# A change to a kernel

A Trainium2 kernel in raw Bass. Each change is traced through the code before it is run; then its result is given, and at the end why.

## The inputs

From the reference program:

~~~python
kernel_name = 'mk_flamingo_gated_d1_seqx_r4_667d55'
~~~

The reference program's inputs, by name, type and shape:

~~~text
x: float32 [8, 112, 256]
ctx_1024: float32 [8, 375, 256]
g_xattn: float32 [1]
g_ffn: float32 [1]
L0_xattn_Wq: float32 [256, 256]
L0_xattn_bq: float32 [256]
L0_xattn_Wk: float32 [256, 256]
L0_xattn_bk: float32 [256]
L0_xattn_Wv: float32 [256, 256]
L0_xattn_bv: float32 [256]
L0_xattn_Wo: float32 [256, 256]
L0_xattn_bo: float32 [256]
L0_ffn_gate_w: float32 [256, 8]
L0_ffn_gate_b: float32 [8]
L0_ffn_sw1: float32 [1, 256, 512]
L0_ffn_sb1: float32 [1, 512]
L0_ffn_sw2: float32 [1, 256, 256]
L0_ffn_sb2: float32 [1, 256]
L0_ffn_rw1: float32 [8, 256, 512]
L0_ffn_rb1: float32 [8, 512]
L0_ffn_rw2: float32 [8, 256, 256]
L0_ffn_rb2: float32 [8, 256]
~~~

## The kernel

This version passes the check below. Parts that the changes do not touch are left out, as marked.

~~~python
from contextlib import ExitStack
import concourse.bass as bass
from concourse import mybir
BF16 = mybir.dt.bfloat16
I32 = mybir.dt.int32
U32 = mybir.dt.uint32
F32 = mybir.dt.float32
F32R = mybir.dt.float32r
ALU = mybir.AluOpType
ACT = mybir.ActivationFunctionType
AX = mybir.AxisListType
B, S, D = 8, 112, 256
HEADS, HD = 16, 16
KC = D // 128
TOK = B * S
HALF = TOK // 2
G = 4
NG = HEADS // G
E = 9
ER = 8
F = 256
PIECES = 3
PW = 512
EPS = 1e-5
NEG = -1e30
LEAST = -3e38
PART = 128
TOP = 2
NT = TOP * TOK // PART + ER - 1
POOL_SUMS = (0, 3, 6)
XG = 4
NV = 4
def block_kernel(nc, x, ctxT, wqT, wkT, wvT, woT, bqk, bvo, gates, gate_w, gate_b, w_all, b_routed,
                 b1_shared, b2_shared, out):
    with ExitStack() as ctx:
        def sb(name, shape, dt=F32, scope=ctx):
            return scope.enter_context(nc.sbuf_tensor(name, shape, dt))
        def sem(name):
            return ctx.enter_context(nc.semaphore(name))
        x_sb = sb("x_sb", [S, B, D])
        w_hi = sb("w_hi", [128, E * PIECES * PW], F32R)
        w_lo = sb("w_lo", [128, E * PIECES * PW], F32R)
        ident = sb("ident", [128, 128])
        gate_cols = sb("gate_cols", [128, 2])
        tanh_gate = sb("tanh_gate", [128, 2])
        stats = sb("stats", [S, B, 6])
        meanvar = sb("meanvar", [S, B, 2])
        std = sb("std", [S, B])
# ... lines 49 to 65 left out
        sums = sb("sums", [S, HEADS], scope=att)
# ... lines 67 to 93 left out
        first = sb("first", [S, B])
        hot = sb("hot", [S, TOP, B, ER])
        both = sb("both", [S, 2 * B, ER], BF16)
        rank = sb("rank", [S, B, ER])
        before = sb("before", [S, S], BF16)
        ones_b = sb("ones_b", [S, 128], BF16)
        iota_j = sb("iota_j", [128, ER, 7])
# ... lines 101 to 143 left out
        gg = sb("gg", [128, 2, F])
        x_flat = x_sb[:, :, :].rearrange("p b d -> p (b d)")
        acc = x2n
        route = ctx.enter_context(ExitStack())
# ... lines 148 to 163 left out
        x_rows = nc.dram_tensor("x_rows", [TOK, D], F32, kind="Internal").ap()
        y_rows = nc.dram_tensor("y_rows", [TOP * TOK + NT * PART, D], F32, kind="Internal").ap()
        bank = [ctx.enter_context(nc.psum_tensor(f"bank{n}", [128, 512], F32)) for n in range(8)]
        def grid(t, p, n, w):
            return t[0:p, 0:n * w].rearrange("p (n w) -> p n w", n=n)
# ... lines 169 to 189 left out
        s_st2 = sem("meanvars_ready")
        s_st, s_stats, s_std, s_rstd, s_xh = (
            sem("stats_ready"), sem("meanvar_ready"), sem("std_ready"), sem("rstd_ready"), sem("xhat_ready"))
        s_xt, s_xts = sem("xhat_transposed"), sem("xhatT_ready")
# ... lines 194 to 200 left out
            sem("probs_ready"), sem("sums_ready"))
        s_pt, s_pts, s_pv = sem("probs_transposed"), sem("pT_ready"), sem("pv_done")
        s_rs, s_re, s_rt, s_rts = (
            sem("rsum_ready"), sem("rexp_ready"), sem("rsum_transposed"), sem("rT_ready"))
# ... lines 205 to 234 left out
        def head_rows(h):
            return slice(HD * (h % 8), HD * (h % 8) + HD)
        @block.sync
        def _(sp):
            def load_x(n):
                half = slice(n * B // 2, (n + 1) * B // 2)
                sp.dma_start(x_sb[:, half, :], x[:, half, :]).then_inc(s_x[n], 16)
            def load_ctx(n):
                half = slice(n * HALF, (n + 1) * HALF)
                sp.dma_start(ctxT_sb[:, :, half], ctxT[:, :, half]).then_inc(s_ctx[n], 16)
# ... lines 245 to 255 left out
            def load_keys(p, h):
                g = h // G
                sp.dma_start(k_diag[head_rows(h), g::2, h % G, bass.ds(p % 2 * 2, 2), :],
                             kT[head_rows(h), :, bass.ds(p * (2 * S), 2 * S)]).then_inc(s_kd[g], 16)
            def load_weights(e, j):
                sp.wait_ge(s_wlo, PIECES * (e - 1) + j + 1)
                sp.dma_start(raw[:, j, :], w_all[bass.ds(PIECES * e + j, 1)].rearrange("a p n -> (a p) n"))\
                    .then_inc(s_raw[j], 16)
            def load_ahead(p, first=False, more=True):
                for b in range(2):
                    for g in range(NG):
                        if g:
                            load_weights(2 * p + 1 + b, g - 1)
                        if more and b == 0:
                            for h in (2 * g, 2 * g + 1):
                                if h % G == 0:
                                    if not first:
                                        sp.wait_ge(s_sc, NG * (2 * p - 1) + h // G + 3)
                                    sp.wait_ge(s_kd[h // G], 16 * G * (p + 1))
                                load_keys(p + 1, h)
# ... lines 276 to 311 left out
        def _(pool):
# ... lines 313 to 321 left out
            def split(e, j):
                    at = bass.ds(PW * (PIECES * e + j), PW)
                    pool.wait_ge(s_whi, PIECES * e + j + 1)
                    nc.gpsimd.tensor_tensor(w_lo[:, at], raw[:, j, :], w_hi[:, at], ALU.subtract)\
                        .then_inc(s_wlo, 1)
            def shift(b, g):
                pool.wait_ge(s_mk, NG * b + g + 1)
                nc.gpsimd.tensor_tensor(sc_sb[:, g % 2, :, :], sc_sb[:, g % 2, :, :],
                                        rowmax[:, g % 2, :].unsqueeze(2).to_broadcast([S, G, S]), ALU.subtract)\
                    .then_inc(s_sh, 1)
# ... lines 332 to 353 left out
            nc.gpsimd.memset(both[:, 0:B, :], 0.0)
            nc.gpsimd.memset(before[:, :], 1.0)
            nc.gpsimd.memset(less[:, :, :], 1.0).then_inc(s_fc, 1)
            pool.wait_ge(s_fc, 3)
            nc.gpsimd.affine_select(out=before[:, :], in_=before[:, :], compare_op=ALU.is_gt, fill=0.0,
                                    base=0, pattern=[[1, S]], channel_multiplier=-1)
            nc.gpsimd.affine_select(out=less[:, :, :], in_=less[:, :, :], compare_op=ALU.is_gt, fill=0.0,
# ... lines 361 to 377 left out
            def gather(t):
                if t >= XG:
                    pool.wait_ge(s_xtp, t - XG + 1)
                nc.gpsimd.indirect_dma_start(
                    xg[:, t % XG, :], None, x_rows, bass.IndirectOffsetOnAxis(ap=tok_i[:, t:t + 1], axis=0),
                    bounds_check=TOK - 1).then_inc(s_xg[t % XG], 16)
            def scatter(t):
                pool.wait_ge(s_yo, t + 1)
                nc.gpsimd.indirect_dma_start(
                    y_rows, bass.IndirectOffsetOnAxis(ap=row_i[:, t:t + 1], axis=0), ye[:, t % 2, :], None,
                    bounds_check=TOP * TOK + NT * PART - 1).then_inc(s_yw[t % 2], 16)
            pool.wait_ge(s_idx, 1)
# ... lines 390 to 397 left out
            for n, b in enumerate(POOL_SUMS):
# ... lines 399 to 401 left out
                pool.wait_ge(s_psum, n + 1)
                nc.gpsimd.tensor_tensor(acc[:, b, :], acc[:, b, :], x_sb[:, b, :], ALU.add).then_inc(s_fin[b], 1)
        @block.tensor
        def _(pe):
            def keep_clock(n, ps=bank[7]):
                for _ in range(n):
                    nc.tensor.matmul(ps[:, 0:256], ident[:, :], ident[:, :].unsqueeze(1).to_broadcast([128, 2, 128]),
                                     start=True, stop=True)
            def project(ps, w, rhs, m, n):
                for k in range(KC):
                    last = nc.tensor.matmul(ps[:, 0:HALF], w[:, k, m * 128:(m + 1) * 128],
                                            rhs[:, k, n * HALF:(n + 1) * HALF], start=(k == 0), stop=(k == KC - 1))
                return last
            def keys(n):
                pe.wait_ge(s_ctx[n], 16)
                if n:
                    pe.wait_ge(s_xts, KC)
                for m in range(KC):
                    project(bank[2 * n + m], wk_sb, ctxT_sb, m, n).then_inc(s_k, 1)
            def turn_xhat(n):
                for b in range(4 * n, 4 * n + 4):
                    pe.wait_ge(s_xh, b + 1)
                    for k in range(KC):
                        mm = nc.tensor.transpose(bank[2 * n + 2 + k][:, (b % 4) * S:(b % 4 + 1) * S],
                                                 xhat[:, b, k * 128:(k + 1) * 128], ident[0:S, 0:S])
                mm.then_inc(s_xt, 1)
            def queries(n):
                pe.wait_ge(s_xts, KC * (n + 1))
                for m in range(KC):
                    if n:
                        pe.wait_ge(s_kt, KC + m + 1)
                    project(bank[4 - 2 * n + m], wq_sb, xhatT, m, 0).then_inc(s_q, 1)
            def values(p):
                if p >= 2:
                    pe.wait_ge(s_vs, p - 1)
                for b in (2 * p, 2 * p + 1):
                    for k in range(KC):
                        mm = nc.tensor.matmul(bank[6 + p % 2][0:S, (b % 2) * D:(b % 2 + 1) * D],
                                              ctxT_sb[:, k, b * S:(b + 1) * S], wv_sb[:, k, :],
                                              start=(k == 0), stop=(k == KC - 1))
                mm.then_inc(s_v, 1)
# ... lines 443 to 452 left out
            def scores(b, g, first):
                if g % 2 == 0:
                    pe.wait_ge(s_qn[g // 2], b + 1)
                pe.wait_ge(s_kd[g % 2], 16 * G * (b // 2 + 1))
                if not (first and g < 2):
                    pe.wait_ge(s_mk, NG * b + g - 1)
                nc.tensor.matmul(sc_ps[g % 2], q_now[:, g // 2, :],
                                 k_diag[:, g, :, bass.ds(b % 4, 1), :].rearrange("p h o s -> p h (o s)"),
                                 start=True, stop=True).then_inc(s_sc, 1)
            def turn(b, g, first):
                pe.wait_ge(s_ex, NG * b + g + 1)
                if not (first and g < 2):
                    pe.wait_ge(s_pts, NG * b + g - 1)
                for h in range(G):
                    mm = nc.tensor.transpose(pT_ps[g % 2][:, h, :], probs[:, g, h, :], ident[0:S, 0:S])
                mm.then_inc(s_pt, 1)
# ... lines 469 to 481 left out
            def turn_rsum(b, first):
                pe.wait_ge(s_re, b + 1)
                if not first:
                    pe.wait_ge(s_rts, b)
                for k in range(KC):
                    mm = nc.tensor.transpose(rT_ps[:, k, :],
                                             rexp[:, 8 * k:8 * k + 8, :].rearrange("p a d -> p (a d)"),
                                             ident[0:S, 0:S])
                mm.then_inc(s_rt, 1)
            def out_proj(b, first):
                pe.wait_ge(s_on, b + 1)
                if first:
                    pe.wait_ge(s_wo, 16)
                    pe.wait_ge(s_vs, B // 2)
                else:
                    pe.wait_ge(s_yb, b)
                for k in range(KC):
                    mm = nc.tensor.matmul(y_ps, oT_sb[:, k, :], wo_sb[:, k, :], start=(k == 0), stop=(k == KC - 1))
                mm.then_inc(s_y, 1)
            def attend(i, now=True, more=True, last=True, second=False, third=False):
                for g in range(NG):
                    if now and g:
                        scores(i, g, False)
                    if not now and g == 1:
                        keep_clock(4)
                    if last and g == 1:
                        out_proj(i - 2, third)
                    turn(i - 1, g, second)
                    if g:
                        pv(i - 1, g - 1, second)
                turn_rsum(i - 1, second)
                if more:
                    scores(i + 1, 0, False)
                pv(i - 1, NG - 1, second)
            pe.wait_ge(s_kt, KC)
            scores(0, 0, True)
# ... lines 518 to 527 left out
            scores(1, 0, False)
            attend(1, last=False, second=True)
            attend(2, third=True)
            with pe.Fori(3, B - 1) as i:
# ... lines 532 to 556 left out
            SHARED = (E - 1) * PIECES * PW
            def shared_up(n, between=None):
                pe.wait_ge(s_x2lo, 2 * (n + 1))
                for m in range(KC):
                    for half in range(2):
                        if between and m and half:
                            between()
                        if n == 0:
# ... lines 565 to 567 left out
                        for k in range(KC):
                            at = SHARED + k * PW + half * F + m * 128
                            terms = ((w_hi, x2T_hi), (w_hi, x2T_lo), (w_lo, x2T_hi))
                            for i, (w, xt) in enumerate(terms):
                                mm = nc.tensor.matmul(bank[2 * m + half][:, 0:HALF], w[:, at:at + 128],
                                                      xt[:, k, n * HALF:(n + 1) * HALF],
                                                      start=(k == 0 and i == 0), stop=(k == KC - 1 and i == 2))
                        mm.then_inc(s_us, 1)
            def count_pairs():
                pe.wait_ge(s_fc, 4)
                pe.wait_ge(s_hot, 1)
                for b in range(B):
                    mm = nc.tensor.matmul(cnt_ps, ones_b[:, :], both[:, B + b, :], start=(b == 0), stop=(b == B - 1))
                mm.then_inc(s_cnt, 1)
                nc.tensor.matmul(pos_ps, before[:, :], both[:, B:, :], start=True, stop=False)
                for back in range(1, B):
                    mm = nc.tensor.matmul(pos_ps, ones_b[:, 0:S], both[:, B - back:2 * B - back, :],
                                          start=False, stop=(back == B - 1))
                mm.then_inc(s_pos, 1)
# ... lines 587 to 589 left out
            def shared_down(n):
                pe.wait_ge(s_gsl, 2 * (n + 1))
                for p in (2 * n, 2 * n + 1):
                    if p == 3:
                        pe.wait_ge(s_idx, 1)
                    for b in (2 * p, 2 * p + 1):
                        ps = bank[4 + p][0:S, (b % 2) * D:(b % 2 + 1) * D]
                        t = slice(b * S, (b + 1) * S)
                        for k in range(KC):
                            at = SHARED + KC * PW + k * D
                            terms = ((gs_hi, w_hi), (gs_hi, w_lo), (gs_lo, w_hi))
                            for i, (g, w) in enumerate(terms):
                                mm = nc.tensor.matmul(ps, g[:, k, t], w[:, at:at + D],
                                                      start=(k == 0 and i == 0), stop=(k == KC - 1 and i == 2))
                    mm.then_inc(s_ys, 1)
            pe.wait_ge(s_slot, 1)
# ... lines 606 to 612 left out
            def split_product(ps, par, sel, parts_hi, parts_lo, col, width, bias_at):
                nc.tensor.matmul(ps, sel[:, par, :].to_broadcast([128, 128]), bias[:, bias_at:bias_at + width],
                                 start=True, stop=False)
                for k in range(KC):
                    rh = w_hi[:, bass.ds(col + k * width, width)]
                    rl = w_lo[:, bass.ds(col + k * width, width)]
                    nc.tensor.matmul(ps, parts_hi[:, par, k, :], rh, start=False, stop=False)
                    nc.tensor.matmul(ps, parts_hi[:, par, k, :], rl, start=False, stop=False)
                    mm = nc.tensor.matmul(ps, parts_lo[:, par, k, :], rh, start=False, stop=(k == KC - 1))
                return mm
            def turn_x(t, n, first):
                par = n % 2
                pe.wait_ge(s_xg[n], (t // XG + 1) * 16)
                if not first:
                    pe.wait_ge(s_xtl, t - 1)
                for k in range(KC):
                    mm = nc.tensor.transpose(xt_ps[par][:, k, :], xg[:, n, k * 128:(k + 1) * 128], ident[:, :])
                mm.then_inc(s_xtp, 1)
            def up(t, par, col, first):
                pe.wait_ge(s_xtl, t + 1)
                if not first:
                    pe.wait_ge(s_gg, t - 1)
                split_product(h_ps[par][:, :], par, sel_up, xT_hi, xT_lo, col, 2 * F, 0).then_inc(s_h, 1)
            def turn_g(t, par, first):
                pe.wait_ge(s_gg, t + 1)
                if not first:
                    pe.wait_ge(s_gtl, t - 1)
                for k in range(2):
                    mm = nc.tensor.transpose(gt_ps[par][:, k, :], gg[:, par, k * 128:(k + 1) * 128], ident[:, :])
                mm.then_inc(s_gt, 1)
            def down(t, par, col, first):
                pe.wait_ge(s_gtl, t + 1)
                if not first:
                    pe.wait_ge(s_yo, t - 1)
                split_product(ye_ps[par][:, 0:D], par, sel_down, gT_hi, gT_lo, col + 2 * PW, D, 2 * F).then_inc(s_ye, 1)
            def column(t):
                return pe.value_load(tile_col[0:1, bass.ds(t, 1)], min_val=0, max_val=(ER - 1) * PIECES * PW)
            def tile_step(t, n, at, first=False, second=False, third=False, more=True):
                par = n % 2
                if more:
                    turn_x(t + 1, (n + 1) % XG, first)
                up(t, par, at[n] if n in at else column(t), first or second)
                if more and n + 1 < XG:
                    at[n + 1] = column(t + 1)
                if second:
                    pe.wait_ge(s_yse, B // 2)
                if not first:
                    turn_g(t - 1, 1 - par, second or third)
                if not (first or second):
                    down(t - 2, par, at[n - 2] if n - 2 in at else column(t - 2), third)
            keep_clock(3, bank[1])
# ... lines 664 to 668 left out
            tile_step(0, 0, at, first=True)
            tile_step(1, 1, at, second=True)
            tile_step(2, 2, at, third=True)
            tile_step(3, 3, at)
# ... lines 673 to 682 left out
        def _(act):
# ... lines 684 to 686 left out
            def root(lo, hi, nth):
                act.wait_ge(s_stats, nth)
                nc.scalar.activation(std[:, lo:hi], std[:, lo:hi], ACT.Sqrt).then_inc(s_std, 1)
            root(0, B // 2, 1)
            act.wait_ge(s_bqk, 16)
            def take_keys(n):
                for m in range(KC):
                    act.wait_ge(s_k, 2 * n + m + 1)
                    nc.scalar.activation(kT[:, m, n * HALF:(n + 1) * HALF], bank[2 * n + m][:, 0:HALF], ACT.Identity,
                                         bias=bqk_sb[:, 1, m:m + 1]).then_inc(s_kt, 1)
            def take_xhatT(n):
                act.wait_ge(s_xt, n + 1)
                if n:
                    act.wait_ge(s_q, KC)
                for k in range(KC):
                    nc.scalar.activation(xhatT[:, k, :], bank[2 * n + 2 + k][:, 0:HALF],
                                         ACT.Copy).then_inc(s_xts, 1)
            def take_queries(b, k, first=False):
                if not first:
                    act.wait_ge(s_sc, NG * (b - 1) + 2 * k + 2)
                nc.scalar.activation(q_now[:, k, :], qT[:, k, bass.ds(b * S, S)], ACT.Copy).then_inc(s_qn[k], 1)
            def take_qT(n):
                for m in range(KC):
                    if n == 0 and m:
                        act.wait_ge(s_qt, 1)
                        take_queries(0, 0, first=True)
                    act.wait_ge(s_q, 2 * n + m + 1)
                    nc.scalar.activation(qT[:, m, n * HALF:(n + 1) * HALF], bank[4 - 2 * n + m][:, 0:HALF],
                                         ACT.Identity, bias=bqk_sb[:, 0, m:m + 1]).then_inc(s_qt, 1)
            def take_values(b):
                for par in range(2):
                    ins = nc.scalar.activation(
                        v_pad[:, :, par, par, :],
                        v_sb[:, bass.ds(b, 1), :].rearrange("p o (a q d) -> p (o a) q d", q=2, d=HD)[:, :, par, :],
                        ACT.Copy)
                ins.then_inc(s_vp, 1)
            def exps(b, g, first):
                act.wait_ge(s_sh, NG * b + g + 1)
                if not first:
                    act.wait_ge(s_pt, NG * (b - 1) + g + 1)
                    act.wait_ge(s_sum, NG * (b - 1) + g + 1)
                nc.scalar.activation(probs[:, g, :, :], sc_sb[:, g % 2, :, :], ACT.Exp, scale=HD ** -0.5)\
                    .then_inc(s_ex, 1)
            def take_pT(b, g, first):
                act.wait_ge(s_pt, NG * b + g + 1)
                if not (first and g < 2):
                    act.wait_ge(s_pv, NG * b + g - 1)
                nc.scalar.activation(pT_sb[:, g % 2, :, :], pT_ps[g % 2], ACT.Copy).then_inc(s_pts, 1)
            def round_weights(e, j):
                act.wait_ge(s_raw[j], 16 * (e + 1))
                nc.scalar.activation(w_hi[:, bass.ds(PW * (PIECES * e + j), PW)], raw[:, j, :], ACT.Copy)\
                    .then_inc(s_whi, 1)
            def take_rT(b, first):
                act.wait_ge(s_rt, b + 1)
                if not first:
                    act.wait_ge(s_on, b)
                nc.scalar.activation(rT_sb[:, :, :], rT_ps, ACT.Copy).then_inc(s_rts, 1)
            def attend(i, now=True, before=True, more=True, first=False, second=False):
                for g in range(NG):
                    if before:
                        take_pT(i - 1, g, second)
                    if g == NG - 1 and before:
                        take_rT(i - 1, second)
                    if g == 0 and before:
                        exps(i - 1, NG - 1, second)
                    if g and now:
                        exps(i, g - 1, first)
                    if g >= 2 and more:
                        take_queries(i + 1, g - 2)
                    if g < PIECES:
                        round_weights(i, g)
                if before:
                    act.wait_ge(s_pv, NG * i)
                if now:
                    take_values(i)
            take_keys(0)
            root(B // 2, B, 2)
            take_xhatT(0)
            act.wait_ge(s_gates, 16)
            nc.scalar.activation(tanh_gate[:, :], gate_cols[:, :], ACT.Tanh).then_inc(s_tg, 1)
            take_qT(0)
            act.wait_ge(s_qt, KC)
            take_queries(0, 1, first=True)
            take_keys(1)
            take_xhatT(1)
            exps(0, 0, True)
            round_weights(0, 0)
            exps(0, 1, True)
            round_weights(0, 1)
            take_queries(1, 0)
            take_qT(1)
            exps(0, 2, True)
            round_weights(0, 2)
            take_queries(1, 1)
            act.wait_ge(s_vs, B // 2)
            act.wait_ge(s_const, 5)
            act.wait_ge(s_qt, 2 * KC)
            take_values(0)
            attend(1, second=True)
            with act.Fori(2, B - 1) as i:
                attend(i)
            attend(B - 1, more=False)
            attend(B, now=False, more=False)
            nc.scalar.preload_act_table(ACT.Sqrt)
            root(0, B, 3)
            nc.scalar.preload_act_table(ACT.Exp)
            for n in range(2):
                act.wait_ge(s_x2t, n + 1)
                for k in range(KC):
                    src, at = bank[2 * n + k][:, 0:HALF], slice(n * HALF, (n + 1) * HALF)
                    nc.scalar.activation(x2T[:, k, at], src, ACT.Copy).then_inc(s_x2t32, 1)
            act.wait_ge(s_gl, 32)
            for n in range(2):
                for k in range(KC):
                    src, at = bank[2 * n + k][:, 0:HALF], slice(n * HALF, (n + 1) * HALF)
                    nc.scalar.activation(x2T_hi[:, k, at], src, ACT.Copy).then_inc(s_x2hi, 1)
                act.wait_ge(s_lgt, n + 1)
                nc.scalar.activation(lgT[:, n * HALF:(n + 1) * HALF], bank[4 + n][0:ER, 0:HALF], ACT.Identity,
                                     bias=gb_sb[:, :]).then_inc(s_lgts, 1)
            act.wait_ge(s_b, 48)
            nc.scalar.activation(b1s_half[:, :], b1s[:, 0:KC], ACT.Copy, scale=0.5).then_inc(s_tha, 1)
            act.wait_ge(s_gexp, 1)
            nc.scalar.activation(pg[:, :, :], pg[:, :, :], ACT.Exp).then_inc(s_gexp, 1)
            act.wait_ge(s_tha, 1)
            def shared_parts(t):
                m, a, b, u = t % 2, a_sh[t % 2], b_sh[t % 2], u_sh[t % 2]
                act.wait_ge(s_us, 2 * t + 1)
                if t == 1:
                    act.wait_ge(s_xr, 32)
                if t >= 2:
                    act.wait_ge(s_gs, t - 1)
                nc.scalar.activation(b, bank[2 * m][:, 0:HALF], ACT.Tanh, bias=b1s_half[:, m:m + 1],
                                     scale=0.5).then_inc(s_tha, 1)
                nc.scalar.activation(a, bank[2 * m][:, 0:HALF], ACT.Identity, bias=b1s_half[:, m:m + 1],
                                     scale=0.5)
                act.wait_ge(s_tha, t + 2)
                nc.scalar.activation(u, b, ACT.Copy, bias=1.0).then_inc(s_aa, 1)
                act.wait_ge(s_us, 2 * t + 2)
                act.wait_ge(s_aa, t + 1)
                nc.scalar.activation(b, bank[2 * m + 1][:, 0:HALF], ACT.Identity,
                                     bias=b1s[:, KC + m:KC + m + 1]).then_inc(s_bb, 1)
            def shared_high(t):
                m, at = t % 2, slice(t // 2 * HALF, (t // 2 + 1) * HALF)
                act.wait_ge(s_gs, t + 1)
                nc.scalar.activation(gs_hi[:, m, at], g_sh[:, m, at], ACT.Copy).then_inc(s_gsh, 1)
            shared_parts(0)
            for t in range(1, 4):
                shared_parts(t)
                shared_high(t - 1)
            shared_high(3)
            def take_x(t, par, first):
                act.wait_ge(s_xtp, t + 1)
                if not first:
                    act.wait_ge(s_h, t - 1)
                nc.scalar.activation(xT_hi[:, par, :, :], xt_ps[par], ACT.Copy).then_inc(s_xth, 1)
            def tanh_a(t, par, first):
                act.wait_ge(s_h, t + 1)
                if not first:
                    act.wait_ge(s_ug, t - 1)
                nc.scalar.activation(th[:, par, :], h_ps[par][:, 0:F], ACT.Tanh, scale=0.5).then_inc(s_th, 1)
            def take_g(t, par, first):
                act.wait_ge(s_gt, t + 1)
                if not first:
                    act.wait_ge(s_ye, t - 1)
                nc.scalar.activation(gT_hi[:, par, :, :], gt_ps[par], ACT.Copy).then_inc(s_gth, 1)
            def weigh(t, par, first):
                act.wait_ge(s_ye, t + 1)
                if not first:
                    act.wait_ge(s_yw[par], (t // 2) * 16)
                nc.scalar.activation(ye[:, par, :], ye_ps[par][:, 0:D], ACT.Copy, scale=slot_w[:, bass.ds(t, 1)])\
                    .then_inc(s_yo, 1)
            def tile_step(t, par, first=False, second=False, third=False, fourth=False, more=True, now=True):
                if now:
                    if more:
                        take_x(t + 1, 1 - par, first)
                    tanh_a(t, par, first or second)
                if not first:
                    take_g(t - 1, 1 - par, second or third)
                if not (first or second):
                    weigh(t - 2, par, third or fourth)
            act.wait_ge(s_idx, 1)
            act.wait_ge(s_sw, 1)
            act.wait_ge(s_bias, 32)
            take_x(0, 0, True)
            tile_step(0, 0, first=True)
            tile_step(1, 1, second=True)
            tile_step(2, 0, third=True)
            tile_step(3, 1, fourth=True)
            with act.Fori(4, NT - 1, 2) as t:
                tile_step(t, 0)
                tile_step(t + 1, 1)
            tile_step(NT - 1, 0, more=False)
            tile_step(NT, 1, now=False)
            weigh(NT - 1, 0, False)
        @block.vector
        def _(dve):
            def norm(src, dst, lo, hi, nth, before):
                for b in range(lo, hi):
                    dve.wait_ge(s_st, before + b - lo + 1)
                    nc.vector.bn_aggr(meanvar[:, b, :], stats[:, b, :]).then_inc(s_st2, 1)
                dve.wait_ge(s_st2, before + hi - lo)
                nc.vector.tensor_scalar(std[:, lo:hi], meanvar[:, lo:hi, 1], EPS, None, ALU.add).then_inc(s_stats, 1)
                dve.wait_ge(s_std, nth)
                nc.vector.reciprocal(rstd[:, lo:hi], std[:, lo:hi]).then_inc(s_rstd, 1)
                dve.wait_ge(s_rstd, nth)
                for b in range(lo, hi):
                    nc.vector.tensor_scalar(dst[:, b, :], src[:, b, :], meanvar[:, b, 0:1], rstd[:, b:b + 1],
                                            ALU.subtract, ALU.mult).then_inc(s_xh, 1)
            for n in range(2):
                lo, hi = n * B // 2, (n + 1) * B // 2
                dve.wait_ge(s_x[n], 16)
                for b in range(lo, hi):
                    nc.vector.bn_stats(stats[:, b, :], x_sb[:, b, :]).then_inc(s_st, 1)
                norm(x_sb, xhat, lo, hi, n + 1, lo)
            dve.wait_ge(s_bvo, 16)
            dve.wait_ge(s_xt, 1)
            def add_bv(p):
                dve.wait_ge(s_v, p + 1)
                nc.vector.tensor_tensor(v_sb[:, 2 * p:2 * p + 2, :], grid(bank[6 + p % 2], S, 2, D),
                                        bvo_sb[:, 0:1, :].to_broadcast([S, 2, D]), ALU.add).then_inc(s_vs, 1)
            def mask_scores(g):
                for h in range(G):
                    ins = nc.vector.tensor_tensor_reduce(
                        out=sc_sb[:, g % 2, h, :], in0=sc_ps[g % 2][:, h, :], in1=mask[:, :], scale=1.0,
                        scalar=LEAST, op0=ALU.add, op1=ALU.max, accum_out=rowmax[:, g % 2, h:h + 1])
                ins.then_inc(s_mk, 1)
            def sum_probs(b, g):
                dve.wait_ge(s_ex, NG * b + g + 1)
                nc.vector.tensor_reduce(sums[:, G * g:G * g + G], probs[:, g, :, :], AX.X, ALU.add)\
                    .then_inc(s_sum, 1)
            def recip_sums(b, first):
                dve.wait_ge(s_sum, NG * (b + 1))
                nc.vector.reciprocal(rsum[:, :], sums[:, :]).then_inc(s_rs, 1)
                dve.wait_ge(s_rs, b + 1)
                if not first:
                    dve.wait_ge(s_rt, b)
                nc.vector.tensor_copy(rexp[:, :, :], rsum[:, :].unsqueeze(2).to_broadcast([S, HEADS, HD]))\
                    .then_inc(s_re, 1)
            def norm_outputs(b, first):
                dve.wait_ge(s_rts, b + 1)
                dve.wait_ge(s_pv, NG * (b + 1))
                if not first:
                    dve.wait_ge(s_y, b)
                nc.vector.tensor_tensor(oT_sb[:, :, :], oT_ps, rT_sb[:, :, :], ALU.mult).then_inc(s_on, 1)
            def residual(b):
                at = bass.ds(b, 1)
                dve.wait_ge(s_y, b + 1)
                nc.vector.tensor_tensor(y_sb[:, :], y_ps, bvo_sb[:, 1, :], ALU.add).then_inc(s_yb, 1)
                dve.wait_ge(s_yb, b + 1)
                xb = x_sb[:, at, :].rearrange("p o d -> p (o d)")
                nc.vector.scalar_tensor_tensor(out=xb, in0=y_sb[:, :], scalar=tanh_gate[0:S, 0:1], in1=xb,
                                               op0=ALU.mult, op1=ALU.add).then_inc(s_x2, 1)
                dve.wait_ge(s_x2, b + 1)
                nc.vector.bn_stats(stats[:, at, :].rearrange("p o d -> p (o d)"), xb).then_inc(s_st, 1)
            def attend(i, now=True, before=True, last=True, first=False, second=False):
                for g in range(NG):
                    if now:
                        dve.wait_ge(s_sc, NG * i + g + 1)
                    if now and g >= 2:
                        sum_probs(i, g - 2)
                    elif before and g < 2:
                        sum_probs(i - 1, g + 2)
                    if now:
                        mask_scores(g)
                    if g == 1 and before:
                        recip_sums(i - 1, second)
                    if g == 2 and last:
                        residual(i - 2)
                if before:
                    norm_outputs(i - 1, second)
            dve.wait_ge(s_tg, 1)
            dve.wait_ge(s_const, 4)
            add_bv(0)
            add_bv(1)
            for g in range(NG):
                dve.wait_ge(s_sc, g + 1)
                if g >= 2:
                    sum_probs(0, g - 2)
                mask_scores(g)
            add_bv(2)
            add_bv(3)
            attend(1, last=False, second=True)
            with dve.Fori(2, B) as i:
                attend(i)
            attend(B, now=False)
            residual(B - 1)
            norm(x_sb, x2n, 0, B, 3, B)
            dve.wait_ge(s_b, 48)
            nc.vector.tensor_copy(b_hi[:, :], b_raw[:, :]).then_inc(s_brow, 1)
            dve.wait_ge(s_brow, 1)
            nc.vector.tensor_tensor(b_lo[:, :], b_raw[:, :], b_hi[:, :], ALU.subtract).then_inc(s_brow, 1)
            steps = [0]
            def step(ins):
                steps[0] += 1
                ins.then_inc(s_chain, 1)
                dve.wait_ge(s_chain, steps[0])
            def over_e(t):
                return t.unsqueeze(2).to_broadcast([S, B, ER])
            dve.wait_ge(s_fc, 4)
            step(nc.vector.tensor_scalar(late[:, 0:1], row8[:, :], ER - 0.5, -float(ER), ALU.is_ge, ALU.mult))
            step(nc.vector.tensor_tensor(row8[:, :], row8[:, :], late[:, 0:1], ALU.add))
            dve.wait_ge(s_lg, 1)
            step(nc.vector.tensor_reduce(gsum[:, :], lg_ps, AX.X, ALU.max))
            nc.vector.tensor_tensor(pg[:, :, :], lg_ps, over_e(gsum[:, :]), ALU.subtract).then_inc(s_gexp, 1)
            dve.wait_ge(s_gexp, 2)
            step(nc.vector.scalar_tensor_tensor(out=eq[:, :, :], in0=pg[:, :, :], scalar=1.0, in1=rank[:, :, :],
                                                op0=ALU.is_equal, op1=ALU.mult))
            step(nc.vector.tensor_reduce(first[:, :], eq[:, :, :], AX.X, ALU.min))
            step(nc.vector.tensor_tensor(hot[:, 0, :, :], eq[:, :, :], over_e(first[:, :]), ALU.is_equal))
            step(nc.vector.scalar_tensor_tensor(out=pg2[:, :, :], in0=hot[:, 0, :, :], scalar=-4.0,
                                                in1=pg[:, :, :], op0=ALU.mult, op1=ALU.add))
            step(nc.vector.tensor_reduce(top[:, 1, :], pg2[:, :, :], AX.X, ALU.max))
            step(nc.vector.tensor_tensor(eq[:, :, :], pg2[:, :, :], over_e(top[:, 1, :]), ALU.is_equal))
            step(nc.vector.tensor_tensor(eq[:, :, :], eq[:, :, :], rank[:, :, :], ALU.mult))
            step(nc.vector.tensor_reduce(first[:, :], eq[:, :, :], AX.X, ALU.min))
            step(nc.vector.tensor_tensor(hot[:, 1, :, :], eq[:, :, :], over_e(first[:, :]), ALU.is_equal))
            nc.vector.tensor_tensor(both[:, B:, :], hot[:, 0, :, :], hot[:, 1, :, :], ALU.add).then_inc(s_hot, 1)
            step(nc.vector.tensor_reduce(gsum[:, :], pg[:, :, :], AX.X, ALU.add))
            step(nc.vector.reciprocal(top[:, 0, :], gsum[:, :]))
            step(nc.vector.tensor_tensor(top[:, 1, :], top[:, 1, :], top[:, 0, :], ALU.mult))
            KB = TOP * B
            top16 = top[:, :, :].rearrange("p k b -> p (k b)")
            step(nc.vector.tensor_copy(top_hi[:, :], top16))
            nc.vector.tensor_copy(vals[:, :, 2], top_hi[:, :].bitcast(F32))
            nc.vector.tensor_tensor(vals[:, :, 3], top16, top_hi[:, :].bitcast(F32), ALU.subtract)
            def shared_low(t):
                m, at = t % 2, slice(t // 2 * HALF, (t // 2 + 1) * HALF)
                dve.wait_ge(s_gsh, t + 1)
                nc.vector.tensor_tensor(gs_lo[:, m, at], g_sh[:, m, at], gs_hi[:, m, at], ALU.subtract)\
                    .then_inc(s_gsl, 1)
            dve.wait_ge(s_cnt, 1)
            step(nc.vector.tensor_tensor(cnt_gt[:, :, :], iota_j[:, :, :],
                                         cnt_ps.unsqueeze(2).to_broadcast([128, ER, 7]), ALU.is_lt))
            step(nc.vector.tensor_reduce(tiles[:, :], cnt_gt[:, :, :], AX.X, ALU.add))
            step(nc.vector.tensor_tensor(t_less[:, :, :], less[:, :, :],
                                         tiles[:, :].unsqueeze(1).to_broadcast([128, ER, ER]), ALU.mult))
            step(nc.vector.tensor_reduce(tile0[:, :], t_less[:, :, :], AX.X, ALU.add))
            dve.wait_ge(s_pos, 1)
            step(nc.vector.scalar_tensor_tensor(out=slots[:, :, :],
                                                in0=tile0[0:S, :].unsqueeze(1).to_broadcast([S, B, ER]),
                                                scalar=float(PART), in1=pos_ps, op0=ALU.mult, op1=ALU.add))
            for k in range(TOP):
                last = nc.vector.tensor_tensor(slot_e[:, k, :, :], hot[:, k, :, :], slots[:, :, :], ALU.mult)
            step(last)
            nc.vector.tensor_reduce(slot[:, :], slot_e[:, :, :, :].rearrange("p k b e -> p (k b) e"), AX.X, ALU.add)\
                .then_inc(s_slot, 1)
            dve.wait_ge(s_slot, 1)
            step(nc.vector.tensor_scalar(slot_ti[:, :], slot[:, :], PART / 2 - 0.5, 1.0 / PART, ALU.subtract, ALU.mult))
            step(nc.vector.tensor_copy(slot_t[:, :], slot_ti[:, :]))
            step(nc.vector.scalar_tensor_tensor(out=slot_p[:, :], in0=slot_t[:, :], scalar=-float(PART),
                                                in1=slot[:, :], op0=ALU.mult, op1=ALU.add))
            step(nc.vector.tensor_tensor(eq_t[:, :, :], iota_tok[:, :].unsqueeze(1).to_broadcast([S, KB, NT]),
                                         slot_t[:, :].unsqueeze(2).to_broadcast([S, KB, NT]), ALU.is_equal))
            nc.vector.tensor_tensor(tile_val[:, :, :, :], eq_t[:, :, :].unsqueeze(2).to_broadcast([S, KB, NV, NT]),
                                    vals[:, :, :].unsqueeze(3).to_broadcast([S, KB, NV, NT]), ALU.mult).then_inc(s_tv, 1)
            shared_low(0)
            shared_low(1)
            nc.vector.tensor_tensor(slot_hot[:, :, :], iota_p[:, :].unsqueeze(1).to_broadcast([S, KB, PART]),
                                    slot_p[:, :].unsqueeze(2).to_broadcast([S, KB, PART]), ALU.is_equal).then_inc(s_tv, 1)
            step(nc.vector.tensor_tensor(t_ge[:, :, :], iota_t[:, :, :],
                                         tile0[:, :].unsqueeze(1).to_broadcast([128, NT, ER]), ALU.is_ge))
            step(nc.vector.tensor_reduce(tile_e[:, :], t_ge[:, :, :], AX.X, ALU.add))
            step(nc.vector.tensor_scalar(tile_e[:, :], tile_e[:, :], -1.0, None, ALU.add))
            nc.vector.tensor_scalar(tile_col[0:1, 0:NT], tile_e[0:1, :], float(PIECES * PW), None, ALU.mult).then_inc(s_te, 1)
            nc.vector.tensor_scalar(e_hot[:, 0:NT], tile_e[:, :], row8[:, 0:1], None, ALU.is_equal).then_inc(s_te, 1)
            shared_low(2)
            shared_low(3)
            dve.wait_ge(s_map, 1)
            step(nc.vector.tensor_copy(smap[:, :, :], map_ps))
            nc.vector.tensor_scalar(late[:, :], smap[:, 1, :], TOK - 0.5, -float(TOK), ALU.is_ge, ALU.mult)
            step(nc.vector.scalar_tensor_tensor(out=empty[:, :], in0=smap[:, 0, :], scalar=1.0, in1=dump[:, :],
                                                op0=ALU.subtract, op1=ALU.mult))
            nc.vector.tensor_tensor(tok_i[:, 0:NT], late[:, :], smap[:, 1, :], ALU.add)
            nc.vector.tensor_tensor(row_i[:, 0:NT], empty[:, :], smap[:, 1, :], ALU.add).then_inc(s_idx, 1)
            step(nc.vector.tensor_tensor(slot_w[:, 0:NT], smap[:, 2, :], smap[:, 3, :], ALU.add))
            nc.vector.tensor_scalar(slot_w[:, 0:NT], slot_w[:, 0:NT], tanh_gate[:, 1:2], None, ALU.mult)\
                .then_inc(s_sw, 1)
            dve.wait_ge(s_xr, 32)
            for p in range(B // 2):
                dve.wait_ge(s_ys, p + 1)
                nc.vector.tensor_tensor(acc[:, 2 * p:2 * p + 2, :], grid(bank[4 + p], S, 2, D),
                                        b2s[:, :].unsqueeze(1).to_broadcast([S, 2, D]), ALU.add).then_inc(s_yse, 1)
            dve.wait_ge(s_yse, B // 2)
            def add_shared(b):
                at = bass.ds(b * D, D)
                nc.vector.scalar_tensor_tensor(out=x_flat[:, at], in0=x2n_all[0:S, at], scalar=tanh_gate[0:S, 1:2],
                                               in1=x_flat[:, at], op0=ALU.mult, op1=ALU.add).then_inc(s_xs, 1)
            def take_x(t, par, first):
                if not first:
                    dve.wait_ge(s_h, t - 1)
                nc.vector.tensor_copy(sel_up[:, par, :], e_hot[:, bass.ds(t, 1)])
                dve.wait_ge(s_xth, t + 1)
                nc.vector.tensor_tensor(xT_lo[:, par, :, :], xt_ps[par], xT_hi[:, par, :, :], ALU.subtract)\
                    .then_inc(s_xtl, 1)
            def gate(t, par, first):
                dve.wait_ge(s_th, t + 1)
                nc.vector.scalar_tensor_tensor(out=ug[:, par, :], in0=th[:, par, :], scalar=1.0,
                                               in1=h_ps[par][:, 0:F], op0=ALU.add, op1=ALU.mult).then_inc(s_ug, 1)
                dve.wait_ge(s_ug, t + 1)
                if not first:
                    dve.wait_ge(s_gt, t - 1)
                nc.vector.scalar_tensor_tensor(out=gg[:, par, :], in0=ug[:, par, :], scalar=0.5,
                                               in1=h_ps[par][:, F:2 * F], op0=ALU.mult, op1=ALU.mult).then_inc(s_gg, 1)
            def take_g(t, par, first=False):
                if not first:
                    dve.wait_ge(s_ye, t - 1)
                nc.vector.tensor_copy(sel_down[:, par, :], e_hot[:, bass.ds(t, 1)])
                dve.wait_ge(s_gth, t + 1)
                nc.vector.tensor_tensor(gT_lo[:, par, :, :], gt_ps[par], gT_hi[:, par, :, :], ALU.subtract)\
                    .then_inc(s_gtl, 1)
            def tile_step(t, par, first=False, second=False, third=False, more=True):
                if more:
                    take_x(t + 1, 1 - par, first)
                gate(t, par, first or second)
                if not first:
                    take_g(t - 1, 1 - par, second or third)
            dve.wait_ge(s_bias, 32)
            take_x(0, 0, True)
            tile_step(0, 0, first=True)
            tile_step(1, 1, second=True)
            tile_step(2, 0, third=True)
            tile_step(3, 1)
            assert (NT - 5) // 2 == B
            with dve.Fori(4, NT - 1, 2) as t:
                tile_step(t, 0)
                tile_step(t + 1, 1)
                add_shared(t // 2 - 2)
            tile_step(NT - 1, 0, more=False)
            take_g(NT - 1, 0)
            dve.wait_ge(s_xs, B)
            for n, b in enumerate(b for b in range(B) if b not in POOL_SUMS):
                dve.wait_ge(s_yback[b], 16)
                nc.vector.tensor_tensor(acc[:, b, :], y_back[:, 0, b, :], y_back[:, 1, b, :], ALU.add)\
                    .then_inc(s_rsum, 1)
                dve.wait_ge(s_rsum, n + 1)
                nc.vector.tensor_tensor(acc[:, b, :], acc[:, b, :], x_sb[:, b, :], ALU.add).then_inc(s_fin[b], 1)
def kernel(**inputs):
    import numpy as np
    import concourse.bacc as bacc
    from concourse.bass_utils import run_bass_kernel_spmd
    def rows(a):
        return np.ascontiguousarray(a.reshape(KC, 128, -1).transpose(1, 0, 2))
    a = {k: np.asarray(v) for k, v in inputs.items()}
    w1 = np.concatenate([a["L0_ffn_rw1"], a["L0_ffn_sw1"]])
    w2 = np.concatenate([a["L0_ffn_rw2"], a["L0_ffn_sw2"]])
    w1 = w1.reshape(E, KC, 128, 2 * F)
    w2 = w2.reshape(E, 1, KC, 128, D).transpose(0, 1, 3, 2, 4).reshape(E, 1, 128, KC * D)
    ctx = a["ctx_1024"][:, :S, :].transpose(2, 0, 1).reshape(D, TOK)
    arrays = {
        "x": np.ascontiguousarray(a["x"].transpose(1, 0, 2)),
        "ctxT": rows(ctx),
        "wqT": rows(a["L0_xattn_Wq"].T), "wkT": rows(a["L0_xattn_Wk"].T),
        "wvT": rows(a["L0_xattn_Wv"].T), "woT": rows(a["L0_xattn_Wo"].T),
        "bqk": np.ascontiguousarray(np.stack([a["L0_xattn_bq"], a["L0_xattn_bk"]]).reshape(2, KC, 128).transpose(2, 0, 1)),
        "bvo": np.stack([a["L0_xattn_bv"], a["L0_xattn_bo"]]),
        "gates": np.concatenate([a["g_xattn"], a["g_ffn"]]),
        "gate_w": rows(a["L0_ffn_gate_w"]),
        "gate_b": a["L0_ffn_gate_b"].reshape(ER, 1),
        "w_all": np.ascontiguousarray(np.concatenate([w1, w2], axis=1).reshape(E * PIECES, 128, PW)),
        "b_routed": np.ascontiguousarray(np.concatenate([a["L0_ffn_rb1"], a["L0_ffn_rb2"]], axis=1)),
        "b1_shared": np.ascontiguousarray(a["L0_ffn_sb1"].reshape(2 * KC, 128).T),
        "b2_shared": a["L0_ffn_sb2"].reshape(D),
    }
    nc = bacc.Bacc("TRN2", target_bir_lowering=False, num_devices=1)
    aps = [nc.dram_tensor(f"in_{n}", v.shape, F32, kind="ExternalInput").ap() for n, v in arrays.items()]
    out = nc.dram_tensor("out", (B, S, D), F32, kind="ExternalOutput").ap()
    block_kernel(nc, *aps, out)
    r = run_bass_kernel_spmd(nc, [{f"in_{n}": v for n, v in arrays.items()}], core_ids=[0])
    return r.results[0]["out"]
~~~

## The check

Each version is built for the chip and then run in the instruction-level simulator with its race detector on. The run must end, and the outputs must be finite and agree with the reference within bounds. A version can fail by a data race, a semaphore race, a deadlock, NaN or inf, wrong values, a read of memory that it has not written, or a refusal by the build. The simulator fills memory that was never written with NaN and refuses most reads of bytes that still belong to an earlier tile. The race detector takes semaphore waits and drains, with what follows from them, as order. Queue order serves between TensorE's matmuls and transposes, except in the row-tile case below; on another engine it does not order a compute instruction's write after an earlier compute instruction's read, whatever the distance. It also counts as data races, when nothing orders them, two engines on one PSUM bank and 32-partition quadrant, reads included; two matmuls from different row tiles of one tiling mode into one bank and quadrant; and two Pool instructions in which different Q7 cores both read or both write the same 16 partitions, the cores being counted from each operand's start partition. A wait on an engine's compute instruction covers its earlier compute instructions. Most reads of SBUF or PSUM bytes last written under another tensor's name are refused, padding included.

## Change 1, to the kernel above

~~~diff
--- before.py
+++ after.py
@@ -917,6 +917,7 @@
             def recip_sums(b, first):
                 dve.wait_ge(s_sum, NG * (b + 1))
                 nc.vector.reciprocal(rsum[:, :], sums[:, :]).then_inc(s_rs, 1)
+            def spread_sums(b, first):
                 dve.wait_ge(s_rs, b + 1)
                 if not first:
                     dve.wait_ge(s_rt, b)
@@ -928,16 +929,19 @@
                 if not first:
                     dve.wait_ge(s_y, b)
                 nc.vector.tensor_tensor(oT_sb[:, :, :], oT_ps, rT_sb[:, :, :], ALU.mult).then_inc(s_on, 1)
-            def residual(b):
-                at = bass.ds(b, 1)
+            def add_bo(b):
                 dve.wait_ge(s_y, b + 1)
                 nc.vector.tensor_tensor(y_sb[:, :], y_ps, bvo_sb[:, 1, :], ALU.add).then_inc(s_yb, 1)
+            def residual(b):
                 dve.wait_ge(s_yb, b + 1)
-                xb = x_sb[:, at, :].rearrange("p o d -> p (o d)")
+                xb = x_sb[:, bass.ds(b, 1), :].rearrange("p o d -> p (o d)")
                 nc.vector.scalar_tensor_tensor(out=xb, in0=y_sb[:, :], scalar=tanh_gate[0:S, 0:1], in1=xb,
                                                op0=ALU.mult, op1=ALU.add).then_inc(s_x2, 1)
+            def take_stats(b):
+                at = bass.ds(b, 1)
                 dve.wait_ge(s_x2, b + 1)
-                nc.vector.bn_stats(stats[:, at, :].rearrange("p o d -> p (o d)"), xb).then_inc(s_st, 1)
+                nc.vector.bn_stats(stats[:, at, :].rearrange("p o d -> p (o d)"),
+                                   x_sb[:, at, :].rearrange("p o d -> p (o d)")).then_inc(s_st, 1)
             def attend(i, now=True, before=True, last=True, first=False, second=False):
                 for g in range(NG):
                     if now:
@@ -946,14 +950,20 @@
                         sum_probs(i, g - 2)
                     elif before and g < 2:
                         sum_probs(i - 1, g + 2)
+                    if g == 2 and before:
+                        spread_sums(i - 1, second)
                     if now:
                         mask_scores(g)
                     if g == 1 and before:
                         recip_sums(i - 1, second)
                     if g == 2 and last:
+                        add_bo(i - 2)
+                    if g == 3 and last:
                         residual(i - 2)
                 if before:
                     norm_outputs(i - 1, second)
+                if last:
+                    take_stats(i - 2)
             dve.wait_ge(s_tg, 1)
             dve.wait_ge(s_const, 4)
             add_bv(0)
@@ -969,7 +979,9 @@
             with dve.Fori(2, B) as i:
                 attend(i)
             attend(B, now=False)
+            add_bo(B - 1)
             residual(B - 1)
+            take_stats(B - 1)
             norm(x_sb, x2n, 0, B, 3, B)
             dve.wait_ge(s_b, 48)
             nc.vector.tensor_copy(b_hi[:, :], b_raw[:, :]).then_inc(s_brow, 1)
~~~

### Trace

1. The diff, hunk by hunk.
- `recip_sums` is cut in two. It keeps the wait on `s_sum` and the reciprocal into `rsum`. The waits on `s_rs` and `s_rt` and the copy into `rexp` move to `spread_sums(b, first)`.
- `residual` is cut into three: `add_bo` (wait `s_y`, write `y_sb`, inc `s_yb`), `residual` (wait `s_yb`, update `x_sb`, inc `s_x2`), `take_stats` (wait `s_x2`, `bn_stats` into `stats`, inc `s_st`).
- `attend` on Vector: `spread_sums(i-1)` goes at g == 2 before `mask_scores(2)`; `add_bo(i-2)` at the end of g == 2; `residual(i-2)` at the end of g == 3; `take_stats(i-2)` after `norm_outputs(i-1)`.
- The tail calls the three pieces for B-1 in order.

2. Names. `recip_sums` still has `b` and `first`. `spread_sums` reads `b`, `first`, `rexp`, `rsum`, all in scope. `take_stats` defines its own `at` and rebuilds the `x_sb` view, since `xb` is now local to `residual`. `residual` uses `bass.ds(b, 1)` inline. No name is left undefined, and operands have the shapes they had before.

3. New Vector order for trip i:
- g=0: wait `s_sc` ≥ 4i+1, `sum_probs(i-1,2)`, `mask_scores(0)`.
- g=1: wait `s_sc` ≥ 4i+2, `sum_probs(i-1,3)`, `mask_scores(1)`, `recip_sums(i-1)`.
- g=2: wait `s_sc` ≥ 4i+3, `sum_probs(i,0)`, `spread_sums(i-1)`, `mask_scores(2)`, `add_bo(i-2)`.
- g=3: wait `s_sc` ≥ 4i+4, `sum_probs(i,1)`, `mask_scores(3)`, `residual(i-2)`.
- Then `norm_outputs(i-1)`, `take_stats(i-2)`.

4. Does `sum_probs(i,0)`, now between the reciprocal and the spread, overwrite `sums` while the reciprocal reads it? `sum_probs(i,0)` writes `sums[:, 0:4]`; the reciprocal of i-1 reads all of `sums`. The check says queue order off TensorE does not order a compute instruction's write after an earlier compute instruction's read. Before the change, `dve.wait_ge(s_rs, b + 1)` stood inside `recip_sums`, at g=1, before `sum_probs(i,0)` at g=2. Now that wait is in `spread_sums`, issued after `sum_probs(i, 0)`. So the direct wait is gone ahead of the write, and another chain must supply the order.

5. The other waits between the reciprocal at g=1 and `sum_probs(i,0)`: `dve.wait_ge(s_sc, NG*i+3)` and, in `sum_probs`, `dve.wait_ge(s_ex, NG*i+1)`. Does either follow from completion of reciprocal(i-1)?
- `s_sc` 4i+3 is `scores(i,2)`: it waits `s_qn[1]` ≥ i+1, `s_kd[0]`, and `s_mk` ≥ 4i+1, which is `mask_scores(0)` of trip i. That mask is before the reciprocal.
- In the tensor `attend(i)`, before `scores(i,2)` come `turn(i-1,0)`, `scores(i,1)` (s_mk ≥ 4i), `out_proj(i-2)`, `turn(i-1,1)` and `pv(i-1,0)`. `out_proj(i-2)` waits `s_on` i-1 and `s_yb` i-2; `turn(i-1,1)` waits `s_ex` ≥ 4(i-1)+2 and `s_pts`. None names `s_rs` or `s_re` of i-1. `turn_rsum(i-1)`, the one that waits `s_re` ≥ i, comes after all g.
- `s_ex` 4i+1 is `exps(i,0)` on Scalar, waiting `s_sh` ≥ 4i+1 (Pool's shift, from `s_mk` ≥ 4i+1, `mask_scores(0)`), `s_pt` ≥ 4(i-1)+1 and `s_sum` ≥ 4(i-1)+1. `s_sum` of 4(i-1)+1 is `sum_probs(i-1,0)`, long before. Earlier on Scalar sit `take_pT(i-1,1)` (s_pt ≥ 4(i-1)+2, s_pv), `exps(i-1,3)`, `round_weights`. None waits on the reciprocal.
The Pool shift waits `s_mk` ≥ 4i+1; the raised counts never pass `mask_scores(1)`, the instruction just before the reciprocal.

6. Could `s_mk` of a later value be involved? A wait met by `mask_scores(2)` of trip i would cover the reciprocal, but that mask is issued after `sum_probs(i,0)`. So no. And `s_sum` in `recip_sums` itself, `dve.wait_ge(s_sum, NG * (b + 1))`, covers the producers, not the reader.

7. Is the order supplied by Vector's own in-order execution? The Trainium skill's Vector page describes a flush between Vector instructions that paces the start of the next, yet warns that it is not a visibility fence. The check counts only semaphore waits and drains as order, and says that queue order on an engine other than TensorE does not order a compute instruction's write after an earlier compute instruction's read, whatever the distance. So the read of `sums[:, 0:4]` by reciprocal(i-1) and the write by `sum_probs(i,0)` stand unordered.

8. First occurrence: `attend(1, last=False, second=True)` has `now` and `before` true. g=1 issues reciprocal(0); g=2 waits `s_sc` ≥ 7, then `sum_probs(1,0)` waits `s_ex` ≥ 5. `exps(1,0)` is in Scalar's `attend(1)` at g=1, after `take_pT(0,1)` and needing `s_sh` ≥ 5 and no more of Vector. The write to `sums[:, 0:4]` is reached with `s_rs` never waited on. `sum_probs(1,1)` at g=3 comes after `spread_sums(0)`, so columns 4:8 are covered.

9. The remaining places. `rexp`: `spread_sums` waits `s_rs` ≥ b+1 and `s_rt` ≥ b, as before. `rsum`: reciprocal(i) writes after `rexp`(i-1) has read; `norm_outputs(i-1)` waits `s_rts` ≥ i, which goes back through `s_rt` to `s_re` ≥ i, so it is ordered.

10. `y_sb`: `add_bo(i-1)` in trip i+1 writes after `residual(i-2)` read it in trip i; `take_stats(i-2)` waits `s_x2` ≥ i-1 at the end of trip i, so that closes. `stats` and `x_sb`: `take_stats` waits on `s_x2`, and `norm` waits on `s_st`.

11. Deadlock: does delaying `s_re` stop anything? `spread_sums(i-1)` needs `s_rt` ≥ i-1 from the previous trip. `turn_rsum(i-1)` comes after `scores(i,3)`, which needs `s_mk` ≥ 4i+2. `mask_scores(2)` waits only on `s_sc` 4i+3 and `s_ex` 4i+1 ahead of it. `add_bo(i-2)` needs `s_y` ≥ i-1, from `out_proj(i-2)` at tensor g=1, before `scores(i,2)`. `attend(B, now=False)` runs `recip_sums(7)` at g=1 and `spread_sums(7)` at g=2. No cycle appears.

12. Values would stay right if the engine's pacing holds. The missing order on `sums[:, 0:4]` is in every trip from 1 to 7 and does not depend on timing, so the forecast is a data race between the reciprocal's read and the next batch's first sum.

Verdict before the run: it fails with a data race (chance of passing: 7 in 100).

### Result

The version failed with a data race.

~~~text
RaceCondition: Single-core race (core 0)
WRITE(sums) without proper synchronization with prior op READ(sums) which is DVE instruction #85, but this WRITE is only synchronized with DVE instructions through #76.
Prior Instruction I-2673 : DVE Reciprocal wait:S[sums_ready]>=4 out=[dt.float32@rsum_set:[[16, 112], [1, 16]]] in=[dt.float32@sums_set:[[16, 112], [1, 16]]]  update:S[rsum_ready]++1
Current Instruction I-2676 : DVE TensorReduce wait:S[probs_ready]>=5 out=[dt.float32@sums_set:[[16, 112], [1, 4]]] in=[dt.float32@probs_set:[[1792, 112], [112, 4], [1, 112]]] op=AluOpType.add axis=AxisListType.X  update:S[sums_ready]++1
~~~

## Trying a fix

Step 8 found it: the message's Reciprocal, #85, is `recip_sums(0)`, and its TensorReduce at `probs_ready` 5 is `sum_probs(1, 0)`, ordered only through #76. The write needs the `s_rs` wait ahead of it; moving that wait alone leaves the split copy where the change put it.

~~~diff
--- before.py
+++ after.py
@@ -919,5 +919,4 @@
                 nc.vector.reciprocal(rsum[:, :], sums[:, :]).then_inc(s_rs, 1)
             def spread_sums(b, first):
-                dve.wait_ge(s_rs, b + 1)
                 if not first:
                     dve.wait_ge(s_rt, b)
@@ -947,4 +946,6 @@
                     if now:
                         dve.wait_ge(s_sc, NG * i + g + 1)
+                    if g == 2 and before:
+                        dve.wait_ge(s_rs, i)
                     if now and g >= 2:
                         sum_probs(i, g - 2)
~~~

At g == 2 the count `i` equals the old `b + 1` for batch i-1, so the reciprocal has completed before `sums[:, 0:4]` is rewritten, and `spread_sums` still follows the same wait. The reciprocal depends only on earlier sums, so no cycle is added. In `attend(B, now=False)` the wait still runs. What remains is a second race hidden by the first, in the moved `y_sb` or statistics pieces; their waits appear to close it. Chance of passing: 92 in 100.

The patched version passed the check.

The run confirms that `sums` is ordered again and that no second fault was hidden; it was not run on a chip. The patch cures the fault with a real wait and keeps the copy into `rexp` after the sum. As before the change, `sum_probs(i, 0)` waits for the reciprocal to complete. A second copy of `sums`, alternated by batch, would be another place to mend.

## Why change 1 failed

The deciding rule is in the check's own text: off TensorE, queue order does not order a compute instruction's write after an earlier compute instruction's read, whatever the distance. Before the change, `recip_sums` itself held the `s_rs` wait at g == 1, ahead of the next batch's first sum. Whether a chip would be harmed is not run: the Trainium skill gives Vector a strict FIFO and measures stale reads after writes.

The trace in hindsight. Steps 4 and 5 decided it, and step 8 named the pair that the message reports.

Step 11 is false where it says "`mask_scores(2)` waits only on `s_sc` 4i+3 and `s_ex` 4i+1": `spread_sums(i - 1, second)` stands ahead of it too, with `s_rs` ≥ i and, after the first trip, `s_rt` ≥ i-1. The conclusion of no deadlock survives, since the patched version keeps those waits ahead of `mask_scores(2)`.

Step 8's "needing `s_sh` ≥ 5 and no more of Vector" leaves out the wait on `s_sum` ≥ 1 in `exps(1, 0)`. That count comes from `sum_probs(0, 0)`, ahead of the reciprocal, so the finding stands.

Step 5 covers `pv` with "None names" and follows Pool's shift; the lines of `pv` and of Pool's loop are left out, and the result bears the step out for the first trip. The trace named no second fault, and the patched version showed none. Trips 2 to 7 are not run in the failing version.

To carry over. When a wait on an engine's own instruction is moved later, check each instruction now issued ahead of the wait for a write to what that instruction reads, or a use of what it writes, and follow the remaining waits to see whether any already orders the two.
